# Stage-1 start-up rework: on-chip transposed tokens for the first two tiles, later mean rows and centring, and per-tile rstd stores

A Trainium2 kernel in raw Bass, reviewed for correctness before it was run.

## The reference

~~~python
import numpy as np
import jax
import jax.numpy as jnp
def _softmax(x, axis=-1):
    return jax.nn.softmax(x, axis=axis)
def _gelu(x):
    return jax.nn.gelu(x, approximate=True)
def _silu(x):
    return jax.nn.silu(x)
def _sigmoid(x):
    return jax.nn.sigmoid(x)
def _layernorm(x, axis=-1, eps=1e-05):
    m = jnp.mean(x, axis=axis, keepdims=True)
    v = jnp.var(x, axis=axis, keepdims=True)
    return (x - m) / jnp.sqrt(v + eps)
def _scatter_add(tgt, idx, src, axis=0):
    return tgt.at[idx].add(src)
def _segment_sum(src, seg, n):
    return jax.ops.segment_sum(src, seg, n)
kernel_name = 'mk_prb_d1_jaxref_r4_54702a'
def setup_inputs(seed: int=0):
    np.random.seed(seed)
    _w = jnp.asarray
    def _L0_attn_setup():
        import jax, jax.numpy as jnp
        import numpy as np
        D_MODEL = 512
        NUM_HEADS = 16
        D_K = D_MODEL // NUM_HEADS
        def _heads(t, B, S):
            return t.reshape(B, S, NUM_HEADS, D_K).transpose(0, 2, 1, 3)
        key = jax.random.key(seed)
        ks = jax.random.split(key, 9)
        s = 1.0 / np.sqrt(D_MODEL)
        x = jax.random.normal(ks[0], (4, 1024, D_MODEL), dtype=jnp.float32)
        wq = jax.random.uniform(ks[1], (D_MODEL, D_MODEL), jnp.float32, -s, s)
        bq = jax.random.uniform(ks[2], (D_MODEL,), jnp.float32, -s, s)
        wk = jax.random.uniform(ks[3], (D_MODEL, D_MODEL), jnp.float32, -s, s)
        bk = jax.random.uniform(ks[4], (D_MODEL,), jnp.float32, -s, s)
        wv = jax.random.uniform(ks[5], (D_MODEL, D_MODEL), jnp.float32, -s, s)
        bv = jax.random.uniform(ks[6], (D_MODEL,), jnp.float32, -s, s)
        wo = jax.random.uniform(ks[7], (D_MODEL, D_MODEL), jnp.float32, -s, s)
        bo = jax.random.uniform(ks[8], (D_MODEL,), jnp.float32, -s, s)
        return {'x': x, 'wq': wq, 'bq': bq, 'wk': wk, 'bk': bk, 'wv': wv, 'bv': bv, 'wo': wo, 'bo': bo}
    _L0_attn_in = _L0_attn_setup()
    def _L0_ffn_setup():
        import jax, jax.numpy as jnp
        import numpy as np
        B, L, D = (2, 256, 512)
        E, TOP_K, RANK, DFF = (8, 2, 8, 1376)
        def _lora(x, A, Bm, scale):
            return x @ A @ Bm * scale
        def _expert_lora(x, A, Bm, w, scale):
            xA = jnp.einsum('bld,edr->bler', x, A)
            xAB = jnp.einsum('bler,erd->bled', xA, Bm) * scale
            return (xAB * w).sum(axis=2)
        key = jax.random.key(seed)
        ks = jax.random.split(key, 18)
        r = lambda k, s, sc: jax.random.normal(k, s, dtype=jnp.float32) * sc
        inv_d = 1.0 / np.sqrt(D)
        inv_f = 1.0 / np.sqrt(DFF)
        return {'x': r(ks[0], (B, L, D), 1.0), 'W_router': r(ks[1], (D, E), inv_d), 'W_gate': r(ks[2], (D, DFF), inv_d), 'W_up': r(ks[3], (D, DFF), inv_d), 'W_down': r(ks[4], (DFF, D), inv_f), 'sA_gate': r(ks[5], (D, RANK), inv_d), 'sB_gate': r(ks[6], (RANK, DFF), 0.02), 'sA_up': r(ks[7], (D, RANK), inv_d), 'sB_up': r(ks[8], (RANK, DFF), 0.02), 'sA_down': r(ks[9], (DFF, RANK), inv_f), 'sB_down': r(ks[10], (RANK, D), 0.02), 'A_gate': r(ks[11], (E, D, RANK), inv_d), 'B_gate': r(ks[12], (E, RANK, DFF), 0.02), 'A_up': r(ks[13], (E, D, RANK), inv_d), 'B_up': r(ks[14], (E, RANK, DFF), 0.02), 'A_down': r(ks[15], (E, DFF, RANK), inv_f), 'B_down': r(ks[16], (E, RANK, D), 0.02), 'expert_bias': jnp.zeros((E,), dtype=jnp.float32)}
    _L0_ffn_in = _L0_ffn_setup()
    _d = {'L0_attn_x': _L0_attn_in['x'], 'L0_attn_wq': _L0_attn_in['wq'], 'L0_attn_bq': _L0_attn_in['bq'], 'L0_attn_wk': _L0_attn_in['wk'], 'L0_attn_bk': _L0_attn_in['bk'], 'L0_attn_wv': _L0_attn_in['wv'], 'L0_attn_bv': _L0_attn_in['bv'], 'L0_attn_wo': _L0_attn_in['wo'], 'L0_attn_bo': _L0_attn_in['bo'], 'L0_ffn_W_router': _L0_ffn_in['W_router'], 'L0_ffn_W_gate': _L0_ffn_in['W_gate'], 'L0_ffn_W_up': _L0_ffn_in['W_up'], 'L0_ffn_W_down': _L0_ffn_in['W_down'], 'L0_ffn_sA_gate': _L0_ffn_in['sA_gate'], 'L0_ffn_sB_gate': _L0_ffn_in['sB_gate'], 'L0_ffn_sA_up': _L0_ffn_in['sA_up'], 'L0_ffn_sB_up': _L0_ffn_in['sB_up'], 'L0_ffn_sA_down': _L0_ffn_in['sA_down'], 'L0_ffn_sB_down': _L0_ffn_in['sB_down'], 'L0_ffn_A_gate': _L0_ffn_in['A_gate'], 'L0_ffn_B_gate': _L0_ffn_in['B_gate'], 'L0_ffn_A_up': _L0_ffn_in['A_up'], 'L0_ffn_B_up': _L0_ffn_in['B_up'], 'L0_ffn_A_down': _L0_ffn_in['A_down'], 'L0_ffn_B_down': _L0_ffn_in['B_down'], 'L0_ffn_expert_bias': _L0_ffn_in['expert_bias']}
    _x0 = _d['L0_attn_x']
    _d['L0_attn_x'] = jax.random.normal(jax.random.fold_in(jax.random.key(seed), 1), (2, 1024, 512), dtype=_x0.dtype)
    del _x0
    return _d
def reference(L0_attn_x, L0_attn_wq, L0_attn_bq, L0_attn_wk, L0_attn_bk, L0_attn_wv, L0_attn_bv, L0_attn_wo, L0_attn_bo, L0_ffn_W_router, L0_ffn_W_gate, L0_ffn_W_up, L0_ffn_W_down, L0_ffn_sA_gate, L0_ffn_sB_gate, L0_ffn_sA_up, L0_ffn_sB_up, L0_ffn_sA_down, L0_ffn_sB_down, L0_ffn_A_gate, L0_ffn_B_gate, L0_ffn_A_up, L0_ffn_B_up, L0_ffn_A_down, L0_ffn_B_down, L0_ffn_expert_bias):
    def _L0_attn_ref(x, wq, bq, wk, bk, wv, bv, wo, bo):
        import jax, jax.numpy as jnp
        import numpy as np
        D_MODEL = 512
        NUM_HEADS = 16
        D_K = D_MODEL // NUM_HEADS
        def _heads(t, B, S):
            return t.reshape(B, S, NUM_HEADS, D_K).transpose(0, 2, 1, 3)
        B, S, _ = x.shape
        Q = _heads(x @ wq.T + bq, B, S)
        K = _heads(x @ wk.T + bk, B, S)
        V = _heads(x @ wv.T + bv, B, S)
        Q = jax.nn.elu(Q) + 1.0
        K = jax.nn.elu(K) + 1.0
        KV = jnp.einsum('bhsd,bhse->bhde', K, V)
        QKV = jnp.einsum('bhsd,bhde->bhse', Q, KV)
        K_sum = jnp.sum(K, axis=-2)
        QK_sum = jnp.einsum('bhsd,bhd->bhs', Q, K_sum)
        out = QKV / (QK_sum[..., None] + 1e-08)
        out = out.transpose(0, 2, 1, 3).reshape(B, S, D_MODEL)
        return out @ wo.T + bo
    def _L0_ffn_ref(x, W_router, W_gate, W_up, W_down, sA_gate, sB_gate, sA_up, sB_up, sA_down, sB_down, A_gate, B_gate, A_up, B_up, A_down, B_down, expert_bias):
        import jax, jax.numpy as jnp
        import numpy as np
        B, L, D = (2, 256, 512)
        E, TOP_K, RANK, DFF = (8, 2, 8, 1376)
        def _lora(x, A, Bm, scale):
            return x @ A @ Bm * scale
        def _expert_lora(x, A, Bm, w, scale):
            xA = jnp.einsum('bld,edr->bler', x, A)
            xAB = jnp.einsum('bler,erd->bled', xA, Bm) * scale
            return (xAB * w).sum(axis=2)
        scale = 1.0 / RANK
        logits = x @ W_router
        scores = jax.nn.sigmoid(logits)
        biased = scores + expert_bias
        _, topk_idx = jax.lax.top_k(biased, TOP_K)
        topk_scores = jnp.take_along_axis(scores, topk_idx, axis=-1)
        topk_w = topk_scores / (topk_scores.sum(-1, keepdims=True) + 1e-08)
        one_hot = jax.nn.one_hot(topk_idx, E, dtype=x.dtype)
        expert_weights = (one_hot * topk_w[..., None]).sum(axis=2)
        w = expert_weights[..., None]
        gate = x @ W_gate + _lora(x, sA_gate, sB_gate, scale) + _expert_lora(x, A_gate, B_gate, w, scale)
        up = x @ W_up + _lora(x, sA_up, sB_up, scale) + _expert_lora(x, A_up, B_up, w, scale)
        hidden = jax.nn.silu(gate) * up
        out = hidden @ W_down + _lora(hidden, sA_down, sB_down, scale) + _expert_lora(hidden, A_down, B_down, w, scale)
        return out
    x = L0_attn_x
    xn = _layernorm(x, axis=-1)
    x = x + _L0_attn_ref(xn, L0_attn_wq, L0_attn_bq, L0_attn_wk, L0_attn_bk, L0_attn_wv, L0_attn_bv, L0_attn_wo, L0_attn_bo) + _L0_ffn_ref(xn, L0_ffn_W_router, L0_ffn_W_gate, L0_ffn_W_up, L0_ffn_W_down, L0_ffn_sA_gate, L0_ffn_sB_gate, L0_ffn_sA_up, L0_ffn_sB_up, L0_ffn_sA_down, L0_ffn_sB_down, L0_ffn_A_gate, L0_ffn_B_gate, L0_ffn_A_up, L0_ffn_B_up, L0_ffn_A_down, L0_ffn_B_down, L0_ffn_expert_bias)
    return x
_drawn_inputs = setup_inputs
def setup_inputs(seed=0):
    import zlib
    import numpy as np
    out = dict(_drawn_inputs(seed))
    spreads = {'L0_ffn_expert_bias': (0.0, 0.8)}
    factors = {'L0_attn_wq': 8.0,
     'L0_attn_bq': 64.0,
     'L0_attn_wk': 8.0,
     'L0_attn_bk': 193.247,
     'L0_attn_wv': 6.189,
     'L0_attn_bv': 4.432,
     'L0_attn_wo': 3.616,
     'L0_ffn_W_router': 8.0,
     'L0_ffn_sA_gate': 8.0,
     'L0_ffn_sB_gate': 8.0,
     'L0_ffn_sA_up': 8.0,
     'L0_ffn_sB_up': 8.0,
     'L0_ffn_sA_down': 8.0,
     'L0_ffn_sB_down': 8.0,
     'L0_ffn_A_gate': 8.0,
     'L0_ffn_B_gate': 8.0,
     'L0_ffn_A_up': 8.0,
     'L0_ffn_B_up': 8.0,
     'L0_ffn_A_down': 8.0,
     'L0_ffn_B_down': 8.0,
     'L0_attn_bo': 3.252}
    for name, (base, spread) in spreads.items():
        noise = np.random.default_rng([zlib.crc32(name.encode()), seed]).standard_normal(out[name].shape)
        drawn = base * np.exp(spread * noise) if base else spread * noise
        out[name] = jnp.asarray(drawn.astype(out[name].dtype))
    for name, factor in factors.items():
        out[name] = (out[name] * factor).astype(out[name].dtype)
    return out
~~~

## The kernel before

This version passed the check below.

Parts that the change does not touch are left out, as marked.

~~~python
import math
from contextlib import ExitStack
import concourse.bass as bass
from concourse import mybir
ALU = mybir.AluOpType
ACT = mybir.ActivationFunctionType
F32 = mybir.dt.float32
F32R = mybir.dt.float32r
P = 128
BATCH, SEQ, D = 2, 1024, 512
TOK = BATCH * SEQ
KD = D // P
TILES = TOK // P
TB = SEQ // P
GT = 4
GN = GT * P
GROUPS = TOK // GN
GB = GROUPS // BATCH
HEADS, DK = 16, 32
HC = P // DK
LO = DK // 2
E, R = 8, 8
TOP_K = 2
ER = E * R
DFF = 1376
FC = -(-DFF // P)
NZ = 2 * ER + 2 * R + E
NV = D + NZ
VA = 3 * P
AUG = DK + 1
UPW = 2 * KD * P
UPB = 2 * 2 * P
UPC = UPW + UPB
DNC = D + ER
DNB = DNC // ER
SHG = P // DK
SHN = -(-FC // SHG)
SH = ER
SL = ER + 2 * R
SH2 = 96
EPS_LN, EPS = 1e-5, 1e-8
RSCALE = 1.0 / R
STAGE2_LOADS = 10
SPLIT_FROM = TILES - 2 * KD
WQ_PART = {SPLIT_FROM + k: k for k in range(KD)}
WO_PART = {SPLIT_FROM + KD + k: k for k in range(KD)}
WO_CHUNK, X3_CHUNK, WQ_CHUNK = 2, 5, 8
ROUTE_STEPS = 10
INPUTS = {
# ... lines 50 to 54 left out
def program(nc, dram, out, scr_x, scr_z, scr_att, scr_w, scr_r):
    ctx = ExitStack()
    with ctx:
        def sem(name):
            return ctx.enter_context(nc.semaphore(name))
        def sb(name, shape, dt=F32):
            return ctx.enter_context(nc.sbuf_tensor(name, shape, dt))
# ... lines 62 to 212 left out
        bank = [ctx.enter_context(nc.psum_tensor(f"bank{i}", [P, 512], F32)) for i in range(2)]
        pair = ctx.enter_context(nc.psum_tensor("bank23", [P, 2, 512], F32))
        bank += [pair[:, 0, :], pair[:, 1, :]]
        bank += [ctx.enter_context(nc.psum_tensor(f"bank{i}", [P, 512], F32)) for i in range(4, 8)]
# ... lines 217 to 343 left out
        out_done = sem("out_done")
        def wait(eng, s, value):
            if not isinstance(value, int) or value > 0:
                eng.wait_ge(s, value)
# ... lines 348 to 355 left out
        def behind(t, n):
            return not isinstance(t, int) or t >= n
        def ahead(t, n):
            return not isinstance(t, int) or t + n < TILES
        def store_half(eng, h):
            cols = slice(h * D // 2, (h + 1) * D // 2)
            eng.wait_ge(o_done, TILES + h)
            eng.dma_start(out[(TILES - 1) * P:TILES * P, cols], res[:, GT - 1, cols]).then_inc(out_done, 16)
        block = ctx.enter_context(nc.Block())
        @block.sync
        def _(sp):
            def load_x(t, s):
                sp.dma_start(xin[:, s, :], dram["x"][bass.ds(t * P, P), :]).then_inc(xin_in[s], 16)
            def load_xt(t, s):
                wait(sp, xtl_done, t - 1)
                sp.dma_start(xtr[:, s:s + 1].rearrange("p o k n -> p o (k n)"),
                             dram["xT"][:, bass.ds(t, 1)].rearrange("p o k n -> p o (k n)")).then_inc(xtr_in[s], 16)
            def load_rb(dst, g, done, n=1):
                sp.dma_start(dst, scr_r[:, g * GN:(g + n) * GN].to_broadcast([P, n * GN])).then_inc(done, 16)
            load_x(0, 0)
            sp.dma_start(ident[:], dram["ident"]).then_inc(ident_in, 16)
            load_xt(0, 0)
            load_x(1, 1)
            for k in range(1, KD, 2):
                sp.dma_start(w_raw[:, 0, k], dram["wkT"][:, k]).then_inc(wk_in[k], 16)
            for k in range(KD):
                sp.dma_start(w_raw[:, 1, k], dram["wvT"][:, k]).then_inc(wv_in[k], 16)
            load_xt(1, 1)
            sp.dma_start(a_raw[:], dram["a_all"]).then_inc(a_in, 16)
            sp.wait_ge(ln_stats, 1)
            load_x(2, 0)
            load_xt(2, 0)
            def x3a_load(j):
                for s in range(2):
                    sp.wait_ge(scr_xd[s], 16 * (j + 1))
                sp.dma_start(x3a[:, bass.ds(j, 1)].rearrange("p t i k n -> p t (i k n)").bitcast(F32), scr_x[:, bass.ds(j, 1)]
                             ).then_inc(x3a_in, 16)
            def x3_load(g):
                sp.dma_start(x3[:].rearrange("p t i k n -> p t (i k n)").bitcast(F32), scr_x[:, bass.ds(g * GT, GT)]
                             ).then_inc(x3_in, 16)
            def store_z(t):
                sp.wait_ge(zt_done, t + 1)
                sp.dma_start(scr_z[:, bass.ds(t, 1)], zt[:].rearrange("p (o k) n -> p o (k n)", o=1).bitcast(F32)
                             ).then_inc(scr_zd, 16)
            def stage1(t, s, more=True):
                if more:
                    sp.wait_ge(ln_stats, t + 2)
                    load_x(t + 3, 1 - s)
                    load_xt(t + 3, 1 - s)
            stage1(0, 0)
            for dst, name in ((hmask, "headmask"), (hcol, "headcol"), (hrow_raw, "headrow"), (lomask, "lomask"), (bv_b, "bv")):
                sp.dma_start(dst[:], dram[name]).then_inc(s2_in, 16)
            def load_up(c, done=up_in):
                sp.dma_start(up_raw[:, bass.ds(c, 1)], dram["ffn_up"][:, bass.ds(c, 1)]).then_inc(done, 16)
            def load_dn(c):
                sp.dma_start(dn_raw[:, bass.ds(c, 1)], dram["ffn_dn"][:, bass.ds(c, 1)]).then_inc(dn_in, 16)
            stage1(1, 1)
            for dst, name in ((bdn_raw, "b_dn"), (sb_dn, "sb_dn")):
                sp.dma_start(dst[:], dram[name]).then_inc(s2_in, 16)
            sp.dma_start(bo_b[:], dram["bo"].to_broadcast([P, D])).then_inc(s2_in, 16)
            stage1(2, 0)
            sp.wait_ge(wsetl_done, 2 * KD)
# ... lines 418 to 432 left out
                load_dn(2 * p + 1)
            for t in range(2 * GT + 2, TILES):
                stage1(t, t % 2, more=(t + 3 < TILES))
                if t < TILES - 1:
                    store_z(t - 2)
                if t < FC:
                    load_dn(t - 2)
                elif t == FC:
                    load_dn(FC - 2)
                    load_dn(FC - 1)
                elif t < FC + 3:
                    load_up(t - FC - 1)
                if t == TILES - 1:
                    sp.wait_ge(rstd_done, TILES)
                    sp.dma_start(scr_r.rearrange("e (t p) -> p (e t)", p=P), rstd[:], allow_slow_non_contiguous=True).then_inc(scr_rd, 16)
            sp.wait_ge(scr_rd, 16)
            load_rb(rb[0][:], 0, rb_in[0])
            sp.wait_ge(k_ready, TILES)
            x3_load(1)
            sp.wait_ge(kf_done, TILES)
            sp.dma_start(sa_dn[:], dram["sa_dn"]).then_inc(sa_in, 16)
            sp.wait_ge(vz_ready, TILES)
            load_rb(rb[1][:], 1, rb_in[1])
            for t in range(TILES - 3, TILES - 1):
                store_z(t)
            def x4_load(g):
                sp.dma_start(x4[:, bass.ds(g % 2, 1)].rearrange("p o t i k n -> p (o t) (i k n)").bitcast(F32),
                             scr_x[:, bass.ds(g * GT, GT)]).then_inc(x4_in, 16)
            def z4_load(g):
                sp.dma_start(z4[:].rearrange("p t k n -> p t (k n)").bitcast(F32), scr_z[:, bass.ds(g * GT, GT)]
                             ).then_inc(z4_in, 16)
            def x3r_load(t, s):
                sp.dma_start(x3r[:, s, :], dram["x"][bass.ds(t * P, P), :]).then_inc(x3r_in[s], 16)
            def att_store(g, more):
                for j in range(GT):
                    t = g * GT + j
                    sp.wait_ge(att_done, t + 1)
                    sp.dma_start(scr_att[bass.ds(t * P, P), :], x3r[:, j, :]).then_inc(att_out, 16)
                if more:
                    sp.wait_ge(att_out, 16 * GT * (g + 1))
# ... lines 473 to 508 left out
            sp.wait_ge(route_done, TILES)
            sp.dma_start(scr_w.rearrange("e (t p) -> p (e t)", p=P), wtok[:].rearrange("p e t -> p (e t)"), allow_slow_non_contiguous=True).then_inc(scr_wd, 16)
            def res_load(g):
                sp.dma_start(res[:], scr_att[bass.ds(g * GN, GN), :].rearrange("(j p) n -> p j n", p=P)).then_inc(res_in, 16)
            def store(g, js=range(GT)):
                for j in js:
                    sp.wait_ge(o_done, g * GT + j + 1)
                    sp.dma_start(out[bass.ds((g * GT + j) * P, P), :], res[:, j, :]).then_inc(out_done, 16)
            def weights_load(g):
                for a in range(2):
                    sp.dma_start(wexp[a * ER:(a + 1) * ER, :],
                                 scr_w[:, bass.ds(g * GN, GN)].unsqueeze(1).to_broadcast([E, R, GN])).then_inc(wexp_in, 16)
            res_load(0)
            sp.wait_ge(scr_wd, 16)
# ... lines 523 to 538 left out
        def _(pool):
# ... lines 540 to 546 left out
            def rstd_of(t, s):
                pool.wait_ge(ln_stats, t + 1)
                nc.gpsimd.tensor_tensor(vare[:], mv[:, s, 1:2], epsln[:], ALU.add).then_inc(vare_done, 1)
                pool.wait_ge(vare_done, t + 2)
                nc.gpsimd.tensor_tensor(rs[:, s:s + 1], vare[:], mhalf[:], ALU.pow).then_inc(rs_done, 1)
                pool.wait_ge(rs_done, t + 1)
                nc.gpsimd.tensor_tensor(nrs[:, s:s + 1], rs[:, s:s + 1], minus[:], ALU.mult).then_inc(ln_rstd, 1)
                nc.gpsimd.tensor_tensor(rstd[:, bass.ds(t, 1)], rs[:, s:s + 1], one[:], ALU.mult).then_inc(rstd_done, 1)
            tt = nc.gpsimd.tensor_tensor
            def links(t):
# ... lines 557 to 609 left out
            def normalised_lo(g, cs=range(KD)):
                for c in cs:
                    pool.wait_ge(qnh_done, g * KD + c + 1)
                    tt(qn_l[:, c, :], qf[g % 2][:, c, :], qn_h[:, c, :].bitcast(F32), ALU.subtract).then_inc(qnl_done, 1)
            for g in range(GROUPS - 1):
                normalised_lo(g)
                residual(g)
            normalised_lo(GROUPS - 1, (0, 1))
            residual(GROUPS - 1)
        @block.scalar
        def _(act):
            def round_to(dst, src):
                return nc.scalar.activation(dst, src, ACT.Copy)
            def values_of(dst, src, s):
                return nc.scalar.activation(dst, src, ACT.Copy, scale=rs[:, s:s + 1])
            def tokens_hi(t, s, uses):
                act.wait_ge(ln_done, t + 1)
                wait(act, scr_xd[s], 16 * uses)
                round_to(xt_h[:, s], xtr[:, s]).then_inc(xth_done, 1)
            def lora_out(t):
                act.wait_ge(zt_ready, t + 1)
                act.wait_ge(scr_zd, 16 * (t + 1))
                pst = ps_zt[:, 0:2 * P].rearrange("p (a n) -> p a n", a=2)
                round_to(zt4[:, :, 1], pst)
                round_to(zt4[0:ER, :, 0], pst[0:ER]).then_inc(zhi_done, 1)
            def store_tokens(t, s):
                act.wait_ge(xtl_done, t + 1)
                act.dma_start(scr_x[:, bass.ds(t, 1)], xt[:, s:s + 1].rearrange("p o i k n -> p o (i k n)").bitcast(F32)
                              ).then_inc(scr_xd[s], 16)
            def stage1(t, half, s):
                first = isinstance(t, int) and t == 0
                if ahead(t, 1):
# ... lines 642 to 644 left out
                act.wait_ge(krelu_done, t + 1)
                wait(act, kf_done, t)
                nc.scalar.activation(kexp[:], krelu[:], ACT.Exp, scale=-1.0).then_inc(kexp_done, 1)
                if first:
# ... lines 649 to 654 left out
                if isinstance(t, int) and t in WQ_PART:
                    act.wait_ge(s2_in, 16 * STAGE2_LOADS)
                    round_to(wq_h[:, WQ_PART[t]], w_raw[:, 1, WQ_PART[t]]).then_inc(wqh_done, 1)
                if isinstance(t, int) and t in WO_PART:
                    round_to(wo_h[:, WO_PART[t]], w_raw[:, 0, WO_PART[t]]).then_inc(woh_done, 1)
                act.wait_ge(zraw_done, t + 1)
                values_of(vf[:, s, KD - 1, :, 0:DK], ps_vz[:, 0:P].rearrange("p (h n) -> p h n", n=DK), s).then_inc(vf_done, 1)
                nc.scalar.activation(rexp[:], zraw[:, s, NZ - E:], ACT.Exp, scale=nrs[:, s:s + 1]).then_inc(rexp_done, 1)
                if behind(t, 2):
                    lora_out(t - 2)
            act.wait_ge(vare_done, 1)
            for k in range(0, KD, 2):
                act.dma_start(w_raw[:, 0, k], dram["wkT"][:, k]).then_inc(wk_in[k], 16)
            act.sem_inc(scr_zd, 16)
            tokens_hi(0, 0, 0)
            for k in range(KD):
                act.wait_ge(wk_in[k], 16)
                round_to(wk_h[:, k], w_raw[:, 0, k]).then_inc(wseth_done, 1)
            for k in range(KD):
                act.wait_ge(wv_in[k], 16)
                round_to(wv_h[:, k], w_raw[:, 1, k]).then_inc(wseth_done, 1)
            act.wait_ge(a_in, 16)
            for k in range(0, KD, 2):
                round_to(a_h[:, k:k + 2], a_raw[:, k:k + 2]).then_inc(wseth_done, 1)
            tiles(act, stage1)
            def kvt_hi(b):
                act.wait_ge(kvt_ready, b + 1)
                wait(act, m_ready, b * KD)
                round_to(kvt_h[:].rearrange("p k n -> p (k n)"), ps_kvt[:]).then_inc(kvt_h_done, 1)
            def m_hi(b, cs):
                for c in cs:
                    act.wait_ge(m_ready, b * KD + c + 1)
                    round_to(m_h[:, b, c], ps_m[b][c][:]).then_inc(m_h_done, 1)
            def query_relus(g, c):
                n = g * KD + c
                act.wait_ge(qs_done, n + 1)
                wait(act, q_done, n - 1)
                q = qf[g % 2][:, c, :]
                nc.scalar.activation(qexp[:, c % 2, :], q, ACT.Relu, scale=-1.0, bias=nbq[:, c:c + 1]).then_inc(qrelu_done, 1)
# ... lines 694 to 701 left out
            def reciprocal_hi(g):
                act.wait_ge(rden_done, g + 1)
                round_to(rr[:], den[:]).then_inc(rrh_done, 1)
            def normalised_hi(g, cs):
                wait(act, att_ready, g * GT)
                for c in cs:
                    act.wait_ge(qn_done, g * KD + c + 1)
                    round_to(qn_h[:, c, :], qf[g % 2][:, c, :]).then_inc(qnh_done, 1)
            def normalised(g, more=True):
                reciprocal_hi(g)
# ... lines 712 to 715 left out
            def split_up(c, s, through):
                act.wait_ge(u_ready, through + 1)
                round_to(up_h[:, s, :], up_raw[:, bass.ds(c, 1), :].rearrange("p o n -> p (o n)")).then_inc(uph_done, 1)
            kvt_hi(0)
            act.wait_ge(kb_done, TILES)
# ... lines 721 to 724 left out
            act.wait_ge(kf_done, TILES)
            round_to(hrow[:], hrow_raw[:]).then_inc(hrow_done, 1)
            queries(0, (1,))
            lora_out(TILES - 2)
            round_to(bdn[:], bdn_raw[:]).then_inc(bdnh_done, 1)
            queries(0, (2, 3))
            m_hi(0, range(KD))
# ... lines 732 to 749 left out
            act.wait_ge(exp_ready, KD * GROUPS)
            act.dma_start(rb_first[:], scr_r[:, 0:GN].to_broadcast([P, GN])).then_inc(rb_first_in, 16)
            split_up(1, 1, 0)
            def split_dn(c, s, through):
                act.wait_ge(d_done, through + 1)
                round_to(dn_h[:, s], dn_raw[:, bass.ds(c, 1), :].rearrange("p o (b n) -> p (o b) n", n=ER)).then_inc(dnh_done, 1)
            def chunk(n, c, s, first=False, last=False, before=None):
                start = isinstance(n, int) and n == 0
                if not last and not start:
# ... lines 759 to 769 left out
                act.wait_ge(h_done, n + 2)
                round_to(hid_h[:, s, :], hf[:]).then_inc(hidh_done, 1)
            def lora_down_hi(g):
                act.wait_ge(zw_done, g + 1)
                round_to(zd1[:], zw[:]).then_inc(zdh_done, 1)
                round_to(zd2[0:ER, :], zw[0:ER, :]).then_inc(zdh_done, 1)
            def group(g, before=None):
                n = g * FC
                if before is not None:
# ... lines 779 to 789 left out
            act.wait_ge(qnl_done, GROUPS * KD)
            nc.scalar.activation(silu[:, 0:1], ident[:, 0:1], ACT.Silu).then_inc(silu_done, 1)
            act.wait_ge(silu_done, 1)
            group(0)
# ... lines 794 to 798 left out
        def _(dve):
            def sub(dst, a, b):
                return nc.vector.tensor_tensor(dst, a, b.bitcast(F32), ALU.subtract)
            def stats_of(t, s, uses):
                dve.wait_ge(xin_in[s], 16 * (uses + 1))
                wait(dve, ln_stats, t)
                nc.vector.bn_stats(stats[:], xin[:, s, :]).then_inc(bn_done, 1)
                dve.wait_ge(bn_done, t + 1)
                nc.vector.memset(spare[:], 0.0)
                nc.vector.bn_aggr(mv[:, s], stats[:]).then_inc(ln_stats, 1)
            def centre(t, s, uses):
                dve.wait_ge(xt_ready, t + 1)
                dve.wait_ge(xtr_in[s], 16 * (uses + 1))
                nc.vector.tensor_tensor(xtr[:, s], xtr[:, s], ps_xt[:, s * P:(s + 1) * P].unsqueeze(1).to_broadcast([P, KD, P]),
                                        ALU.subtract).then_inc(ln_done, 1)
            def tokens_lo(t, s):
                dve.wait_ge(xth_done, t + 1)
                sub(xt_l[:, s], xtr[:, s], xt_h[:, s]).then_inc(xtl_done, 1)
            def key_values(t, pair):
                dve.wait_ge(kv_ready, t + 1)
                acc = kvacc[:, bass.ds(pair // (TB // 2), 1)].rearrange("p o k n -> p (o k n)")
                nc.vector.tensor_tensor(acc, acc, ps_kv[:, 0:KD * AUG], ALU.add).then_inc(kvacc_done, 1)
                dve.wait_ge(kvacc_done, pair + 2)
            def compare(t):
                dve.wait_ge(rden1_done, t + 1)
                nc.vector.reciprocal(score[:], rden1[:]).then_inc(score_done, 1)
                dve.wait_ge(score_done, 2 * t + 1)
                nc.vector.tensor_tensor(biased[:], score[:], eb_b[:], ALU.add).then_inc(score_done, 1)
                dve.wait_ge(score_done, 2 * t + 2)
                other = biased[:].unsqueeze(1).to_broadcast([P, E, E])
# ... lines 829 to 835 left out
            def lora_weighted(t, s):
                dve.wait_ge(route_done, t + 1)
                wait(dve, zt_ready, t)
                shared = zraw[:, s, 2 * ER:2 * ER + 2 * R].rearrange("p (a o r) -> p a o r", a=2, o=1)
                nc.vector.tensor_scalar(zst[:, :, SH:].rearrange("p a (b c) -> p a b c", c=2 * R)[:, :, 0:3, 0:R],
# ... lines 841 to 853 left out
            def stage1(t, half, s):
                first = isinstance(t, int) and t == 0
                dve.wait_ge(k_ready, t + 1)
                wait(dve, kf_done, t)
                dve.wait_ge(ln_rstd, t + 1)
                nc.vector.scalar_tensor_tensor(kb[:], ps_k[:], rs[:, s:s + 1], bk_b[:], ALU.mult, ALU.add).then_inc(kb_done, 1)
# ... lines 860 to 863 left out
                if behind(t, 2):
                    lora_weighted(t - 2, s)
                if ahead(t, 2):
                    stats_of(t + 2, s, half + 1)
                if not first:
                    select(t - 1)
                dve.wait_ge(kexp_done, t + 1)
                if s == 0:
                    wait(dve, kv_ready, t)
                nc.vector.scalar_tensor_tensor(kf[:, s, :], kb[:], 0.0, kexp[:], ALU.max, ALU.add).then_inc(kf_done, 1)
                if isinstance(t, int) and t == TILES - 2:
                    heads_of(0)
                if ahead(t, 2):
                    centre(t + 2, s, half + 1)
                dve.wait_ge(vz_ready, t + 1)
                if behind(t, 2):
                    dve.wait_ge(zst_done, t - 1)
                nc.vector.tensor_copy(zraw[:, s], ps_z).then_inc(zraw_done, 1)
                if first:
                    dve.wait_ge(consts_in, 64)
                    nc.vector.tensor_scalar(nbq[:], bq_c[:], -1.0, None, ALU.mult).then_inc(nbq_done, 1)
                if s == 0 and not first:
                    key_values(t - 1, half - 1)
                if isinstance(t, int) and t in WQ_PART:
                    k = WQ_PART[t]
                    dve.wait_ge(wqh_done, k + 1)
                    sub(wq_l[:, k], w_raw[:, 1, k], wq_h[:, k]).then_inc(wql_done, 1)
                if isinstance(t, int) and t in WO_PART:
                    k = WO_PART[t]
                    dve.wait_ge(woh_done, k + 1)
                    sub(wo_l[:, k], w_raw[:, 0, k], wo_h[:, k]).then_inc(wol_done, 1)
                if behind(t, 2):
                    lora_lo(t - 2)
            stats_of(0, 0, 0)
            stats_of(1, 1, 0)
            centre(0, 0, 0)
            tokens_lo(0, 0)
            for k in range(KD):
                dve.wait_ge(wseth_done, k + 1)
                sub(wk_l[:, k], w_raw[:, 0, k], wk_h[:, k]).then_inc(wsetl_done, 1)
            for k in range(KD):
                dve.wait_ge(wseth_done, KD + k + 1)
                sub(wv_l[:, k], w_raw[:, 1, k], wv_h[:, k]).then_inc(wsetl_done, 1)
                if k == KD - 1:
                    centre(1, 1, 0)
            for k in range(0, KD, 2):
                dve.wait_ge(wseth_done, 2 * KD + k // 2 + 1)
                sub(a_l[:, k:k + 2], a_raw[:, k:k + 2], a_h[:, k:k + 2]).then_inc(wsetl_done, 1)
            dve.sem_inc(kvacc_done, 1)
            dve.wait_ge(bk_in, 16)
            def heads_of(b):
                for c in range(KD):
                    nc.vector.scalar_tensor_tensor(kvb[:, c, :], bv_b[:, c, :], kvacc[:, b, c, DK:AUG],
                                                   kvacc[:, b, c, 0:DK], ALU.mult, ALU.add).then_inc(kvb_done, 1)
                dve.wait_ge(kvb_done, (b + 1) * KD)
                nc.vector.tensor_tensor(kvm[:, b].rearrange("p k (h n) -> p k h n", n=DK),
                                        kvb[:].unsqueeze(2).to_broadcast([P, KD, HC, DK]),
# ... lines 921 to 926 left out
            def m_lo(b, cs):
                for c in cs:
                    dve.wait_ge(m_h_done, b * KD + c + 1)
                    sub(m_l[:, b, c], ps_m[b][c][:], m_h[:, b, c]).then_inc(m_l_done, 1)
            def query_scaled(g, c):
                dve.wait_ge(q_ready, g * KD + c + 1)
# ... lines 933 to 970 left out
            def reciprocals(g):
                dve.wait_ge(den_ready, g + 1)
                nc.vector.tensor_scalar(den[:], ps_den[:], EPS, None, ALU.add).then_inc(dene_done, 1)
                dve.wait_ge(dene_done, g + 1)
                nc.vector.reciprocal(den[:], den[:]).then_inc(rden_done, 1)
# ... lines 976 to 984 left out
            def normalised_lo(g, cs):
                for c in cs:
                    dve.wait_ge(qn_done, g * KD + c + 1)
                    dve.wait_ge(qnh_done, g * KD + c + 1)
                    sub(qn_l[:, c, :], qf[g % 2][:, c, :], qn_h[:, c, :]).then_inc(qnl_done, 1)
            def group(g, last=False):
                if g > 1:
# ... lines 992 to 1028 left out
            dve.wait_ge(bdnh_done, 1)
            sub(bdn[0:ER, 1], bdn_raw[0:ER, 1], bdn[0:ER, 1]).then_inc(bdn_done, 1)
            queries(0, (2,))
            query_scaled(0, 3)
# ... lines 1033 to 1057 left out
            def gate_scaled(n, g):
# ... lines 1059 to 1066 left out
                nc.vector.tensor_tensor(silu[:], ps_g[:], r, ALU.mult).then_inc(gs_done, 1)
            def chunk(n, c, s, g, last=False, due=None):
                start = isinstance(n, int) and n == 0
                if not last and not start:
# ... lines 1071 to 1080 left out
                dve.wait_ge(hidh_done, n + 2)
                sub(hid_l[:, s, :], hf[:], hid_h[:, s, :]).then_inc(hidl_done, 1)
            def lora_down_weighted(g):
                dve.wait_ge(zd_ready, g + 1)
                dve.wait_ge(wexp_in, 32 * (g + 1))
                nc.vector.tensor_tensor(zw[:], ps_zd[:], wexp[:], ALU.mult).then_inc(zw_done, 1)
            def lora_down_lo(g):
                dve.wait_ge(zdh_done, 2 * g + 1)
                sub(zd2[ER:2 * ER, :], zw[0:ER, :], zd1[0:ER, :]).then_inc(zdl_done, 1)
            def results(g, halves=False):
                dve.wait_ge(res_in, 16 * (g + 1))
                for j in range(GT):
# ... lines 1093 to 1099 left out
                    else:
                        nc.vector.scalar_tensor_tensor(res[:, j, :], ps_out[j][:], r, res[:, j, :], ALU.mult, ALU.add).then_inc(o_done, 1)
            def late_group(g, before=None):
                n = g * FC
                if before is not None:
# ... lines 1105 to 1128 left out
        def _(pe):
            def product(dst, lhs, rhs, start, stop, **kw):
                (lh, ll), (rh, rl) = lhs, rhs
                nc.tensor.matmul(dst, lh, rh, start=start, stop=False, **kw)
                nc.tensor.matmul(dst, lh, rl, start=False, stop=False, **kw)
                return nc.tensor.matmul(dst, ll, rh, start=False, stop=stop, **kw)
            def tile_of(dst, s, wh, wl, split_before=None, upper=None):
                for k in range(KD):
                    if split_before is not None:
                        pe.wait_ge(wsetl_done, split_before + k + 1)
                    if upper is not None and k == 2:
                        pe.wait_ge(wsetl_done, upper)
                    last = product(dst, (xt_h[:, s, k, :], xt_l[:, s, k, :]), (wh[:, k, :], wl[:, k, :]),
                                   k == 0, k == KD - 1)
                return last
            def mean_rows(t, s):
                pe.wait_ge(ln_stats, t + 1)
                wait(pe, ln_done, t - 1)
                nc.tensor.transpose(ps_xt[:, s * P:(s + 1) * P], mv[:, s, 0:1].to_broadcast([P, P]), ident[:]
                                    ).then_inc(xt_ready, 1)
            def keys_by_values(t, pair, s):
                pe.wait_ge(kf_done, t + 1)
                pe.wait_ge(vf_done, t + 1)
                if s == 0:
                    pe.wait_ge(kvacc_done, pair + 1)
                for c in range(KD):
                    for h in range(HC):
                        col = c * P + h * DK
                        last = nc.tensor.matmul(ps_kv[h * DK:(h + 1) * DK, c * AUG:(c + 1) * AUG],
                                                kf[:, s, col:col + DK], vf[:, s, c, h, :],
                                                start=(s == 0 and c == 0), stop=(s == 1), skip_group_check=True)
                last.then_inc(kv_ready, 1)
            def lora_transposed(t):
                pe.wait_ge(zst_done, t + 1)
                wait(pe, zt_done, t)
                for k in range(2):
                    last = nc.tensor.transpose(ps_zt[:, k * P:(k + 1) * P], zst[:, k, :], ident[:])
                last.then_inc(zt_ready, 1)
            def stage1(t, half, s):
                first = isinstance(t, int) and t == 0
                pe.wait_ge(xtl_done, t + 1)
                wait(pe, kb_done, t)
                tile_of(ps_k[:], s, wk_h, wk_l, split_before=0 if first else None).then_inc(k_ready, 1)
                if first:
                    mean_rows(1, 1)
                if s == 0 and behind(t, 2):
                    keys_by_values(t - 2, half - 1, 0)
                    keys_by_values(t - 1, half - 1, 1)
                wait(pe, va_done, t)
                tile_of(ps_va, s, va_h[:, :, 0:VA], va_l[:, :, 0:VA], split_before=KD if first else None
                        ).then_inc(va_ready, 1)
                if ahead(t, 2):
                    mean_rows(t + 2, s)
                wait(pe, vf_done, t)
                if first:
                    pe.wait_ge(wsetl_done, 2 * KD + 1)
                tile_of(ps_vz, s, va_h[:, :, VA:], va_l[:, :, VA:], upper=2 * KD + 2 if first else None
                        ).then_inc(vz_ready, 1)
                if behind(t, 2):
                    lora_transposed(t - 2)
            pe.sem_inc(u_ready, 1)
            pe.sem_inc(d_done, 1)
            def keep_busy(dst, n):
                for _ in range(n):
                    nc.tensor.matmul(dst[:, 0:P], ident[:], ident[:], start=True, stop=True)
            pe.wait_ge(ident_in, 16)
            keep_busy(ps_t, 5)
            mean_rows(0, 0)
            keep_busy(ps_t, 8)
            tiles(pe, stage1)
            def kv_transposed(b):
                pe.wait_ge(kvm_done, b + 1)
                wait(pe, kvt_l_done, b)
                for c in range(KD):
                    last = nc.tensor.transpose(ps_kvt[:, c * P:(c + 1) * P], kvm[:, b, c, :], ident[:])
                last.then_inc(kvt_ready, 1)
            def m_of(b):
                pe.wait_ge(kvt_l_done, b + 1)
                pe.wait_ge(wol_done, KD)
                for c in range(KD):
                    product(ps_m[b][c][:], (kvt_h[:, c, :], kvt_l[:, c, :]), (wo_h[:, c, :], wo_l[:, c, :]),
                            True, True).then_inc(m_ready, 1)
            def queries(g, cs=range(KD)):
# ... lines 1212 to 1218 left out
                for c in cs:
                    wait(pe, qs_done, g * KD + c - 1)
                    for k in range(KD):
                        cols = slice(c * P, (c + 1) * P)
# ... lines 1223 to 1226 left out
            def denominators(g):
                pe.wait_ge(kcur_done, g // GB + 1)
                wait(pe, qn_done, (g - 1) * KD + 1)
                pe.wait_ge(q_done, (g + 1) * KD)
                wait(pe, dnm_done, min(g * SHG, FC))
                wait(pe, rden_done, g)
                for c in range(KD):
                    last = nc.tensor.matmul(ps_den[c * DK:(c + 1) * DK, :], kcur[:, g // GB, c, :], qf[g % 2][:, c, :], start=True, stop=True)
                last.then_inc(den_ready, 1)
            def expand(g):
                pe.wait_ge(rr_done, g + 1)
                wait(pe, qn_done, g * KD)
                for c in range(KD):
                    strip = slice(c * DK, (c + 1) * DK)
                    nc.tensor.matmul(ps_exp[c][:], hrow[strip, :], rr[strip, :], start=True, stop=True).then_inc(exp_ready, 1)
            def attention(g, js, banks=ps_att):
                pe.wait_ge(qnl_done, (g + 1) * KD)
# ... lines 1244 to 1303 left out
            group3(2)
            def gate_or_up(g, n, s, a, first=False):
                pe.wait_ge(upl_done, n + 1)
                dst, free, ready, uses = ((ps_g, gs_done, g_ready, n), (ps_u, h_done, u_ready, n + 1))[a]
                if isinstance(n, int) and n == 0:
                    free, uses = ((qn_done, GROUPS * KD), (att_done, TILES - GT - 1))[a]
                if first:
                    pe.wait_ge(x4_in, 16 * (g + 1))
                pe.wait_ge(free, uses)
                for k in range(KD):
                    cols = slice((a * KD + k) * P, (a * KD + k + 1) * P)
# ... lines 1315 to 1324 left out
            def gate_up(g, n, s):
                gate_or_up(g, n, s, 0)
                gate_or_up(g, n, s, 1)
            def down(g, n, s, first=False, last=False, final=False):
                def lora_down(first, last):
                    nc.tensor.matmul(ps_zd[:], dn[:, s, DNB - 1].rearrange("p a n -> p (a n)"), hid_h[:, s, :], start=first,
                                     stop=False, skip_group_check=True)
# ... lines 1332 to 1335 left out
                if first:
                    wait(pe, o_done, g * GT)
                if last:
                    lora_down(first, last).then_inc(zd_ready, 1)
                for j in range(GT):
                    if final and j == GT - 1:
# ... lines 1342 to 1387 left out
def kernel(**inputs):
# ... lines 1389 to 1437 left out
    arrays = {
# ... lines 1439 to 1446 left out
        "b_dn": np.tile(experts_out(given["B_down"])[None], (2, 1, 1)).reshape(P, 1, D).repeat(2, axis=1),
# ... lines 1448 to 1454 left out
    for name, shape in INPUTS.items():
        feeds[f"in_{name}"] = np.ascontiguousarray(arrays[name])
        assert feeds[f"in_{name}"].shape == shape
        dram[name] = nc.dram_tensor(f"in_{name}", shape, F32, kind="ExternalInput").ap()
    out = nc.dram_tensor("out_0", (TOK, D), F32, kind="ExternalOutput").ap()
    scr_x = nc.dram_tensor("scr_x", (P, TILES, 2 * KD * P), F32, kind="Internal").ap()
    scr_z = nc.dram_tensor("scr_z", (P, TILES, 4 * P), F32, kind="Internal").ap()
    scr_att = nc.dram_tensor("scr_att", (TOK, D), F32, kind="Internal").ap()
    scr_w = nc.dram_tensor("scr_w", (E, TOK), F32, kind="Internal").ap()
    scr_r = nc.dram_tensor("scr_r", (1, TOK), F32, kind="Internal").ap()
# ... lines 1465 to 1468 left out
~~~

## The change

The change shortens the start of the kernel. The first two token tiles no longer load a transposed copy from DRAM: VectorE centres the token-major tile that is already loaded, TensorE transposes it into `ps_xt`, and the high and low splits read that bank. The freed DMA slots bring the key and value weights in sooner, and the mean transposes and centring of later tiles move behind the value matmul. The reciprocal deviations are written to `scr_r` tile by tile instead of in one scattered store at the end of stage 1.

~~~diff
--- before.py
+++ after.py
@@ -369,19 +369,21 @@
             def load_xt(t, s):
                 wait(sp, xtl_done, t - 1)
                 sp.dma_start(xtr[:, s:s + 1].rearrange("p o k n -> p o (k n)"),
                              dram["xT"][:, bass.ds(t, 1)].rearrange("p o k n -> p o (k n)")).then_inc(xtr_in[s], 16)
+            def store_rstd(t):
+                sp.wait_ge(rstd_done, t + 1)
+                sp.dma_start(scr_r[:, bass.ds(t * P, P)].rearrange("o p -> p o"), rstd[:, bass.ds(t, 1)], allow_slow_non_contiguous=True
+                             ).then_inc(scr_rd, 16)
             def load_rb(dst, g, done, n=1):
                 sp.dma_start(dst, scr_r[:, g * GN:(g + n) * GN].to_broadcast([P, n * GN])).then_inc(done, 16)
             load_x(0, 0)
             sp.dma_start(ident[:], dram["ident"]).then_inc(ident_in, 16)
-            load_xt(0, 0)
-            load_x(1, 1)
             for k in range(1, KD, 2):
                 sp.dma_start(w_raw[:, 0, k], dram["wkT"][:, k]).then_inc(wk_in[k], 16)
+            load_x(1, 1)
             for k in range(KD):
                 sp.dma_start(w_raw[:, 1, k], dram["wvT"][:, k]).then_inc(wv_in[k], 16)
-            load_xt(1, 1)
             sp.dma_start(a_raw[:], dram["a_all"]).then_inc(a_in, 16)
             sp.wait_ge(ln_stats, 1)
             load_x(2, 0)
             load_xt(2, 0)
@@ -401,8 +403,11 @@
                 if more:
                     sp.wait_ge(ln_stats, t + 2)
                     load_x(t + 3, 1 - s)
                     load_xt(t + 3, 1 - s)
+                if ahead(t, 1):
+                    store_rstd(t + 1)
+            store_rstd(0)
             stage1(0, 0)
             for dst, name in ((hmask, "headmask"), (hcol, "headcol"), (hrow_raw, "headrow"), (lomask, "lomask"), (bv_b, "bv")):
                 sp.dma_start(dst[:], dram[name]).then_inc(s2_in, 16)
             def load_up(c, done=up_in):
@@ -441,12 +446,9 @@
                     load_dn(FC - 2)
                     load_dn(FC - 1)
                 elif t < FC + 3:
                     load_up(t - FC - 1)
-                if t == TILES - 1:
-                    sp.wait_ge(rstd_done, TILES)
-                    sp.dma_start(scr_r.rearrange("e (t p) -> p (e t)", p=P), rstd[:], allow_slow_non_contiguous=True).then_inc(scr_rd, 16)
-            sp.wait_ge(scr_rd, 16)
+            sp.wait_ge(scr_rd, 16 * TILES)
             load_rb(rb[0][:], 0, rb_in[0])
             sp.wait_ge(k_ready, TILES)
             x3_load(1)
             sp.wait_ge(kf_done, TILES)
@@ -622,11 +624,16 @@
                 return nc.scalar.activation(dst, src, ACT.Copy)
             def values_of(dst, src, s):
                 return nc.scalar.activation(dst, src, ACT.Copy, scale=rs[:, s:s + 1])
             def tokens_hi(t, s, uses):
-                act.wait_ge(ln_done, t + 1)
+                early = isinstance(t, int) and t < 2
+                if early:
+                    act.wait_ge(xt_ready, t + 1)
+                else:
+                    act.wait_ge(ln_done, t + 1)
                 wait(act, scr_xd[s], 16 * uses)
-                round_to(xt_h[:, s], xtr[:, s]).then_inc(xth_done, 1)
+                src = ps_xt[:].rearrange("p (k n) -> p k n", n=P) if early else xtr[:, s]
+                round_to(xt_h[:, s], src).then_inc(xth_done, 1)
             def lora_out(t):
                 act.wait_ge(zt_ready, t + 1)
                 act.wait_ge(scr_zd, 16 * (t + 1))
                 pst = ps_zt[:, 0:2 * P].rearrange("p (a n) -> p a n", a=2)
@@ -665,12 +672,13 @@
             act.wait_ge(vare_done, 1)
             for k in range(0, KD, 2):
                 act.dma_start(w_raw[:, 0, k], dram["wkT"][:, k]).then_inc(wk_in[k], 16)
             act.sem_inc(scr_zd, 16)
-            tokens_hi(0, 0, 0)
             for k in range(KD):
                 act.wait_ge(wk_in[k], 16)
                 round_to(wk_h[:, k], w_raw[:, 0, k]).then_inc(wseth_done, 1)
+                if k == 0:
+                    tokens_hi(0, 0, 0)
             for k in range(KD):
                 act.wait_ge(wv_in[k], 16)
                 round_to(wv_h[:, k], w_raw[:, 1, k]).then_inc(wseth_done, 1)
             act.wait_ge(a_in, 16)
@@ -807,14 +815,20 @@
                 nc.vector.memset(spare[:], 0.0)
                 nc.vector.bn_aggr(mv[:, s], stats[:]).then_inc(ln_stats, 1)
             def centre(t, s, uses):
                 dve.wait_ge(xt_ready, t + 1)
-                dve.wait_ge(xtr_in[s], 16 * (uses + 1))
+                dve.wait_ge(xtr_in[s], 16 * uses)
                 nc.vector.tensor_tensor(xtr[:, s], xtr[:, s], ps_xt[:, s * P:(s + 1) * P].unsqueeze(1).to_broadcast([P, KD, P]),
                                         ALU.subtract).then_inc(ln_done, 1)
+            def centre_first(t, s):
+                dve.wait_ge(ln_stats, t + 1)
+                nc.vector.tensor_scalar(xtr[:, s].rearrange("p k n -> p (k n)"), xin[:, s, :], mv[:, s, 0:1], None, ALU.subtract
+                                        ).then_inc(ln_done, 1)
             def tokens_lo(t, s):
+                early = isinstance(t, int) and t < 2
                 dve.wait_ge(xth_done, t + 1)
-                sub(xt_l[:, s], xtr[:, s], xt_h[:, s]).then_inc(xtl_done, 1)
+                src = ps_xt[:].rearrange("p (k n) -> p k n", n=P) if early else xtr[:, s]
+                sub(xt_l[:, s], src, xt_h[:, s]).then_inc(xtl_done, 1)
             def key_values(t, pair):
                 dve.wait_ge(kv_ready, t + 1)
                 acc = kvacc[:, bass.ds(pair // (TB // 2), 1)].rearrange("p o k n -> p (o k n)")
                 nc.vector.tensor_tensor(acc, acc, ps_kv[:, 0:KD * AUG], ALU.add).then_inc(kvacc_done, 1)
@@ -872,14 +886,14 @@
                     wait(dve, kv_ready, t)
                 nc.vector.scalar_tensor_tensor(kf[:, s, :], kb[:], 0.0, kexp[:], ALU.max, ALU.add).then_inc(kf_done, 1)
                 if isinstance(t, int) and t == TILES - 2:
                     heads_of(0)
-                if ahead(t, 2):
-                    centre(t + 2, s, half + 1)
                 dve.wait_ge(vz_ready, t + 1)
                 if behind(t, 2):
                     dve.wait_ge(zst_done, t - 1)
                 nc.vector.tensor_copy(zraw[:, s], ps_z).then_inc(zraw_done, 1)
+                if ahead(t, 2):
+                    centre(t + 2, s, half + 1)
                 if first:
                     dve.wait_ge(consts_in, 64)
                     nc.vector.tensor_scalar(nbq[:], bq_c[:], -1.0, None, ALU.mult).then_inc(nbq_done, 1)
                 if s == 0 and not first:
@@ -894,19 +908,21 @@
                     sub(wo_l[:, k], w_raw[:, 0, k], wo_h[:, k]).then_inc(wol_done, 1)
                 if behind(t, 2):
                     lora_lo(t - 2)
             stats_of(0, 0, 0)
-            stats_of(1, 1, 0)
-            centre(0, 0, 0)
-            tokens_lo(0, 0)
+            centre_first(0, 0)
             for k in range(KD):
                 dve.wait_ge(wseth_done, k + 1)
                 sub(wk_l[:, k], w_raw[:, 0, k], wk_h[:, k]).then_inc(wsetl_done, 1)
+                if k == 0:
+                    tokens_lo(0, 0)
             for k in range(KD):
                 dve.wait_ge(wseth_done, KD + k + 1)
                 sub(wv_l[:, k], w_raw[:, 1, k], wv_h[:, k]).then_inc(wsetl_done, 1)
+                if k == 0:
+                    stats_of(1, 1, 0)
                 if k == KD - 1:
-                    centre(1, 1, 0)
+                    centre_first(1, 1)
             for k in range(0, KD, 2):
                 dve.wait_ge(wseth_done, 2 * KD + k // 2 + 1)
                 sub(a_l[:, k:k + 2], a_raw[:, k:k + 2], a_h[:, k:k + 2]).then_inc(wsetl_done, 1)
             dve.sem_inc(kvacc_done, 1)
@@ -1140,10 +1156,17 @@
                         pe.wait_ge(wsetl_done, upper)
                     last = product(dst, (xt_h[:, s, k, :], xt_l[:, s, k, :]), (wh[:, k, :], wl[:, k, :]),
                                    k == 0, k == KD - 1)
                 return last
+            def transpose_tokens(t):
+                pe.wait_ge(ln_done, t + 1)
+                wait(pe, xtl_done, t)
+                for k in range(KD):
+                    last = nc.tensor.transpose(ps_xt[:, k * P:(k + 1) * P], xtr[:, t, k, :], ident[:])
+                last.then_inc(xt_ready, 1)
             def mean_rows(t, s):
                 pe.wait_ge(ln_stats, t + 1)
+                pe.wait_ge(xtl_done, 2)
                 wait(pe, ln_done, t - 1)
                 nc.tensor.transpose(ps_xt[:, s * P:(s + 1) * P], mv[:, s, 0:1].to_broadcast([P, P]), ident[:]
                                     ).then_inc(xt_ready, 1)
             def keys_by_values(t, pair, s):
@@ -1168,23 +1191,23 @@
                 first = isinstance(t, int) and t == 0
                 pe.wait_ge(xtl_done, t + 1)
                 wait(pe, kb_done, t)
                 tile_of(ps_k[:], s, wk_h, wk_l, split_before=0 if first else None).then_inc(k_ready, 1)
-                if first:
-                    mean_rows(1, 1)
                 if s == 0 and behind(t, 2):
                     keys_by_values(t - 2, half - 1, 0)
                     keys_by_values(t - 1, half - 1, 1)
                 wait(pe, va_done, t)
                 tile_of(ps_va, s, va_h[:, :, 0:VA], va_l[:, :, 0:VA], split_before=KD if first else None
                         ).then_inc(va_ready, 1)
-                if ahead(t, 2):
-                    mean_rows(t + 2, s)
+                if first:
+                    transpose_tokens(1)
                 wait(pe, vf_done, t)
                 if first:
                     pe.wait_ge(wsetl_done, 2 * KD + 1)
                 tile_of(ps_vz, s, va_h[:, :, VA:], va_l[:, :, VA:], upper=2 * KD + 2 if first else None
                         ).then_inc(vz_ready, 1)
+                if ahead(t, 2):
+                    mean_rows(t + 2, s)
                 if behind(t, 2):
                     lora_transposed(t - 2)
             pe.sem_inc(u_ready, 1)
             pe.sem_inc(d_done, 1)
@@ -1192,10 +1215,10 @@
                 for _ in range(n):
                     nc.tensor.matmul(dst[:, 0:P], ident[:], ident[:], start=True, stop=True)
             pe.wait_ge(ident_in, 16)
             keep_busy(ps_t, 5)
-            mean_rows(0, 0)
-            keep_busy(ps_t, 8)
+            transpose_tokens(0)
+            keep_busy(ps_t, 4)
             tiles(pe, stage1)
             def kv_transposed(b):
                 pe.wait_ge(kvm_done, b + 1)
                 wait(pe, kvt_l_done, b)
~~~

## The check

The check is the build for the chip, then a run in the instruction-level simulator with its race detector on. The run must end, and the outputs must be finite and agree with the reference within bounds. The ways it can end:

A. it passes
B. a data race: two accesses to the same memory (SBUF, PSUM or DRAM) that nothing orders, a PSUM bank conflict among them
C. a semaphore race: a wait that different increments can meet, or an increment or clear that is not ordered with a wait and can change what the wait sees
D. deadlock or hang: instructions wait on each other for ever, whether the build finds the cycle, the simulator stops, or the run times out
E. NaN or inf turns up in an output or on the way
F. wrong values: finite, but they differ from the reference by more than the check allows
G. a read of memory that was never written or still holds another tile's data, or an access out of bounds
H. the build refuses the kernel: no space, an operand or instruction that the hardware rules do not allow, or a check of the builder such as low-precision accumulation
I. the chip stops the program with an error

## The review, before the run

**`xin`, the input slots (least trusted).** Before the change the only stage-1 reader shown is `bn_stats` in `stats_of`. The semaphore `ln_stats`, raised by `bn_aggr`, was therefore a correct release for the slot. SP relies on it twice:
- `sp.wait_ge(ln_stats, 1)` then `load_x(2, 0)`.
- In `stage1(0, 0)`, `sp.wait_ge(ln_stats, t + 2)` then `load_x(3, 1)`.

`load_x` itself waits on nothing.

The change adds a second reader. `centre_first` does `dve.wait_ge(ln_stats, t + 1)` and then reads `xin[:, s, :]`. This read comes after the increment that frees the slot and signals only `ln_done`, which SP does not wait for before either load.

Slot 0: `ln_stats` reaches 1, and both `centre_first(0, 0)` and the DMA of tile 2 into `xin[:, 0]` become free to run. Nothing orders them. `load_xt(2, 0)` does wait for `xtl_done` 1, but it comes after `load_x(2, 0)`.

Slot 1 is wider. `stats_of(1, 1)` runs at `k == 0` of the wv loop and `centre_first(1, 1)` at `k == KD - 1`. Three waits on `wseth_done` and three 512-column subtractions lie between them. By then SP needs only `xtl_done` 1, `rstd_done` 1 and `ln_stats` 2 before issuing `load_x(3, 1)`. Tile 3 could land before tile 1 is centred, so the values could be wrong too. The race detector should report the unordered read and write first.

**`xtr`.** `centre_first` writes it and `transpose_tokens` reads it after `ln_done` t+1. The refill `load_xt(t)` waits for `xtl_done` t-1. That covers the transpose through `xt_ready`, `xth_done` and `xtl_done`. Safe.

**`xtr_in` counts.** Tiles 0 and 1 no longer load. `centre(t + 2, s, half + 1)` now waits `16 * uses`: 16 for tile 2 and 32 for tile 4. This matches the loads.

**`ps_xt`.** Tile 0's transposes precede `tokens_hi(0)` through `xt_ready` 1, and `tokens_lo(0)` follows `xth_done` 1. Tile 1's transposes wait for `xtl_done` 1. `mean_rows(2)` waits for `xtl_done` 2, so it cannot overwrite tile 1. For later tiles, `ln_stats` t+3 is raised by DVE after `centre(t + 1)` in its own order, so moving both ends keeps PE and DVE apart on the bank. `keep_busy(ps_t, …)` already ran beside DVE reads of `ps_xt` in the passing version.

**Width of `ps_xt`.** Four 128-column blocks need 512 fp32 columns, one bank. The declaration is not shown. A narrower view would be refused at build, a small risk.

**Deadlock.** ACT's `tokens_hi(1)` needs `xt_ready` 2. PE gives it after the key tile and the first value tile, which need only preamble work from ACT and DVE. `mean_rows(2)` needs `tokens_lo(1)` and `stats_of(2)`, and neither depends on it. `centre(t + 2)` sits behind `vz_ready`, which PE raises before `mean_rows(t + 2)`. No cycle found.

**`scr_rd`.** `store_rstd(0)` plus t+1 for t = 0..14 makes 16 stores, or 256, provided the omitted SP lines call `stage1` for every tile between. The only wait shown is `16 * TILES`, the full total, so sharing one semaphore is sound. Each store follows its own `rstd_done`.

**Layout and numerics.** Block k of the centred token tile transposes to features by tokens, the shape `xtr[:, s, k, :]` had. The fp32 transpose against `ident` is of the kind already used for `zst`. The subtraction reads one PSUM operand, which is allowed.

Chances: A 5%, B 87%, C 1%, D 2%, E 0%, F 2%, G 1%, H 2%, I 0%.

Forecast: B

## The result

The version failed with a data race.

~~~text
RaceCondition: Single-core race (core 0)
WRITE(xin_90) without proper synchronization with prior op READ(xin_90) which is DVE instruction #4, but this WRITE is only synchronized with DVE instructions through #3. The current op is SDMA packets on HWDGE queue of SP (qSPDynamicHW) engines 0,1,2,3,4,5,6,7,8,9,10,11,12,13,14,15 (#10 on engine 0).
Prior Instruction I-1555 : DVE TensorScalarPtr wait:S[ln_stats]>=1 out=[dt.float32@xtr_117_set:[[1024, 128], [1, 512]]] in=[dt.float32@xin_90_set:[[1024, 128], [1, 512]], dt.float32@mv_94_set:[[4, 128], [1, 1]]] op0=AluOpType.subtract reverse0=False op1=AluOpType.bypass reverse1=False apply_transpose=False is_tensor_scalar_addr=False is_scalar_tensor_tensor=False is_tensor_tensor_scan=False negate_second_output=False  update:S[ln_done]++1
Current Instruction I-151 :  SP DMACopy wait:S[ln_stats]>=1 out=[dt.float32@xin_90_set:[[1024, 128], [1, 512]]] in=[dt.float32@in_x_set+131072:[[512, 128], [1, 512]]] queue=qSPDynamicHW mode=Copy oob_is_err=True cce_op=AluOpType.bypass single_packet=False ant_dge_precooked=True  update:S[xin_even]+=16
~~~

## The repair

A later version passed the same check. Against the failing version:

~~~diff
--- before.py
+++ after.py
@@ -378,36 +378,36 @@
                 sp.dma_start(dst, scr_r[:, g * GN:(g + n) * GN].to_broadcast([P, n * GN])).then_inc(done, 16)
             load_x(0, 0)
             sp.dma_start(ident[:], dram["ident"]).then_inc(ident_in, 16)
             for k in range(1, KD, 2):
                 sp.dma_start(w_raw[:, 0, k], dram["wkT"][:, k]).then_inc(wk_in[k], 16)
             load_x(1, 1)
             for k in range(KD):
                 sp.dma_start(w_raw[:, 1, k], dram["wvT"][:, k]).then_inc(wv_in[k], 16)
             sp.dma_start(a_raw[:], dram["a_all"]).then_inc(a_in, 16)
-            sp.wait_ge(ln_stats, 1)
+            sp.wait_ge(ln_done, 1)
             load_x(2, 0)
             load_xt(2, 0)
             def x3a_load(j):
                 for s in range(2):
                     sp.wait_ge(scr_xd[s], 16 * (j + 1))
                 sp.dma_start(x3a[:, bass.ds(j, 1)].rearrange("p t i k n -> p t (i k n)").bitcast(F32), scr_x[:, bass.ds(j, 1)]
                              ).then_inc(x3a_in, 16)
             def x3_load(g):
                 sp.dma_start(x3[:].rearrange("p t i k n -> p t (i k n)").bitcast(F32), scr_x[:, bass.ds(g * GT, GT)]
                              ).then_inc(x3_in, 16)
             def store_z(t):
                 sp.wait_ge(zt_done, t + 1)
                 sp.dma_start(scr_z[:, bass.ds(t, 1)], zt[:].rearrange("p (o k) n -> p o (k n)", o=1).bitcast(F32)
                              ).then_inc(scr_zd, 16)
             def stage1(t, s, more=True):
                 if more:
-                    sp.wait_ge(ln_stats, t + 2)
+                    sp.wait_ge(ln_done if isinstance(t, int) and t == 0 else ln_stats, t + 2)
                     load_x(t + 3, 1 - s)
                     load_xt(t + 3, 1 - s)
                 if ahead(t, 1):
                     store_rstd(t + 1)
             store_rstd(0)
             stage1(0, 0)
             for dst, name in ((hmask, "headmask"), (hcol, "headcol"), (hrow_raw, "headrow"), (lomask, "lomask"), (bv_b, "bv")):
                 sp.dma_start(dst[:], dram[name]).then_inc(s2_in, 16)
             def load_up(c, done=up_in):
~~~

## Which parts matter

Each of these was run through the same check:

- only the part of the repair at lines 387 to 387 (from `sp.wait_ge(ln_stats, 1)`) of the failing version: failed with a data race ("RaceCondition: Single-core race (core 0) / READ(xin_90) without proper synchronization with prior op WRITE(xin_90) that updates xin_odd to 32, but this READ only waited on xin_odd >= 16. The prior op is SDMA packets on HWDGE queue of SP (qSPDynamicHW) engines 0,1,2,3,4,5,6,7,8,9,10,11,12,13,14,15 (#13 on engine 0). / Prior Instruction I-157 :  SP DMACopy wait:S[ln_stats]>=2 out=[dt.float32@xin_90_set+512:[[1024, 128], [1, 512]]] in=[dt.float32@in_x_set+196608:[[512, 128], [1, 512]]] queue=qSPDynamicHW mode=Copy oob_is_err=True cce_op=AluOpType.bypass sin")
- only the part of the repair at lines 404 to 404 (from `sp.wait_ge(ln_stats, t + 2)`) of the failing version: failed with a data race, as before

## Why

**The fault.** `xin` has two slots, and `load_x` contains no wait, so the caller's wait is the only thing that frees a slot. Before the change, `bn_stats` read the slot and `bn_aggr` raised `ln_stats` after it. Waiting on `ln_stats` was then enough.

The change adds a later reader. `centre_first` does `dve.wait_ge(ln_stats, t + 1)`, reads `xin[:, s, :]`, and raises only `ln_done`. The increment that lets it start is the same one that tells SP the slot may be refilled.

**How the message arises.** On DVE, `stats_of(0, 0, 0)` issues `bn_stats`, `memset` and `bn_aggr`, which are instructions 1 to 3. `centre_first(0, 0)` is instruction 4. It is the `TensorScalarPtr` in the message, with `wait:S[ln_stats]>=1` and `update:S[ln_done]++1`.

SP waits with `sp.wait_ge(ln_stats, 1)`, which orders it after instruction 3 and no further. It then issues `load_x(2, 0)`. The source offset 131072 is 2 × 128 × 512, so this is tile 2, and `xin_even` is the semaphore of slot 0. The write is "only synchronized with DVE instructions through #3", and the read is #4.

**The second race.** Slot 1 has the same gap. In SP's `stage1(0, 0)`, `sp.wait_ge(ln_stats, t + 2)` waits for 2 and then `load_x(3, 1)` runs. `centre_first(1, 1)` still has to read slot 1, three wv subtractions after `stats_of(1, 1, 0)`.

The run with only line 387 repaired exposes this. The write there has `wait:S[ln_stats]>=2`, offset 196608 = 3 × 65536 (tile 3), and lands at `xin_90_set+512`, which is slot 1. The write is now the prior operation and the read the current one, so in that run the simulator handled the refill first. The read had only waited for `xin_odd >= 16`, the value from tile 1's load.

The printed text stops before naming the reading instruction. By the code it is `centre_first(1, 1)`: tile 1's `bn_stats` is already ordered before that write through `ln_stats` 2.

**The repair.** Line 387 becomes `sp.wait_ge(ln_done, 1)`. `ln_done` 1 is raised by `centre_first(0, 0)` itself, the last reader of tile 0 in slot 0.

Line 404 waits for `ln_done` 2 on the trip `t == 0`. The increments of `ln_done` all come from DVE in order, so 2 belongs to `centre_first(1, 1)`.

This is a cure: each refill now follows completion of the last read of that slot. Both lines are needed. Line 387 alone leaves the slot-1 race, and line 404 alone fails as before.

From `t = 1` on, `ln_stats` remains right. `load_x(t + 3, 1 - s)` then replaces tile t+1, which is at least tile 2. In the code shown, such tiles are read from `xin` only by `bn_stats`, because `centre` works on `xtr`.

**Not involved.** The use of `ps_xt` for tokens, the moved `mean_rows` and `centre`, the `xtr_in` count, `store_rstd` and the new weight order all stand unchanged in the version that passed.

**Not settled.** No run shows the output values the race would have given, because the detector stopped the run first.

## On a chip

It would be a real hazard on a chip: the Trainium skill's "Trainium Architecture — The Big Picture" says engines run in parallel and meet only through semaphores, and nothing here holds the refill back from the read. Slot 1 is the more exposed, since three subtractions delay the read and the simulator took the refill first; tile 1's mean could then be subtracted from tile 3's tokens. No run on a chip is shown.

## The review in hindsight

The review was right, in the letter and in the place. The deciding step was to list the readers of `xin` before and after the change, and to see that `centre_first` reads "after the increment that frees the slot and signals only `ln_done`".

It also treated the two slots separately and called slot 1 the wider window. The run with only line 387 repaired bears that out: the slot-1 race is independent and remains when only that line is mended as in the repair. Its finding of a full-total wait on `scr_rd`, matching `xtr_in` counts and no deadlock agrees with the later version, which kept those lines and passed.

## What to carry to other kernels

When a change adds a reader to a buffer, find every wait that permits a refill of that buffer and ask whether its semaphore is raised by the new last reader or by an earlier one. The increment that lets the new reader start comes before its read, so a wait that this increment satisfies does not show that the read is done. Check each slot of a double buffer and each call site on its own: here two waits in different places had the same gap, and mending either one alone still failed.
